# A change to a kernel

A Trainium2 kernel in Tile. Each change is traced through the code before it is run; then its result is given, and at the end why.

## The inputs

The reference program's inputs, by name, type and shape:

~~~text
x: float32 [32, 64, 256]
cond_1024: float32 [32, 256]
L0_cond_Wx: float32 [256, 1024]
L0_cond_Wh: float32 [256, 1024]
L0_cond_b: float32 [1024]
L0_ffn_k0: bool [512, 1024]
L0_ffn_k1: bool [1024, 1024]
L0_ffn_k2: bool [1024, 256]
L0_ffn_s0: float32 []
L0_ffn_s1: float32 []
L0_ffn_s2: float32 []
~~~

## The kernel

This version passes the check below.

~~~python
from collections import deque
from contextlib import ExitStack
import concourse.bass as bass
import concourse.tile as tile
from concourse import mybir
from concourse.bass import ts
from concourse._compat import with_exitstack
F32 = mybir.dt.float32
F32R = mybir.dt.float32r
U8 = mybir.dt.uint8
AF = mybir.ActivationFunctionType
ALU = mybir.AluOpType
PSUM = bass.MemoryType.PSUM
@with_exitstack
def lstm_ffn(ctx: ExitStack, tc: tile.TileContext, x, cond, wx_d, wh_d, b_d, k0_d, k1_d, k2_d, s0_d, s1_d, s2_d, out):
    nc = tc.nc
    P = 128
    N, T, D = x.shape
    H = cond.shape[1]
    G = 4 * H
    NQ = 4
    HQ = H // NQ
    F0 = k0_d.shape[1]
    F1 = k1_d.shape[1]
    FC0, FC1 = F0 // P, F1 // P
    NM = G // P
    SB = 16
    NB = T // SB
    TB = SB * N
    SH = 4
    PER_STEP = 12
    const = ctx.enter_context(tc.tile_pool(name="const", bufs=1))
    xpool = ctx.enter_context(tc.tile_pool(name="x", bufs=4))
    gpool = ctx.enter_context(tc.tile_pool(name="xg", bufs=NB))
    apool = ctx.enter_context(tc.tile_pool(name="act", bufs=22))
    hpool = ctx.enter_context(tc.tile_pool(name="hist", bufs=2))
    cell = ctx.enter_context(tc.tile_pool(name="cell", bufs=2))
    opool = ctx.enter_context(tc.tile_pool(name="o", bufs=2))
    upool = ctx.enter_context(tc.tile_pool(name="bits", bufs=4))
    ps_g = ctx.enter_context(tc.tile_pool(name="ps_g", bufs=2, space=PSUM))
    ps_f = ctx.enter_context(tc.tile_pool(name="ps_f", bufs=4, space=PSUM))
    ps_o = ctx.enter_context(tc.tile_pool(name="ps_o", bufs=2, space=PSUM))
    ctx.enter_context(tc.manual_schedule())
    def act(shape, dtype, name):
        return apool.tile(shape, dtype, tag="act", name=name)
    xq = {}
    def load_x(i, half, engines):
        t = xq[i, half] = xpool.tile([P, SB // 2, HQ], F32, tag="x", name=f"x{i}_{half}")
        t0 = i * SB + half * (SB // 2)
        for q in range(NQ):
            engines[q % len(engines)].dma_start(
                out=t[q * N : (q + 1) * N], in_=x[:, t0 : t0 + SB // 2, ts(q, HQ)]
            )
    wx_rows = wx_d.rearrange("(q b j) g -> q j b g", q=NQ, b=2)
    wxf = []
    def load_wx(g, engine):
        t = act([P, 2, H], F32, f"wx{g}")
        for q in range(NQ):
            engine.dma_start(out=t[q * 32 : (q + 1) * 32], in_=wx_rows[q, :, :, ts(g, H)])
        wxf.append(t)
    load_wx(0, nc.gpsimd)
    load_x(0, 0, [nc.sync])
    load_x(0, 1, [nc.scalar, nc.sync])
    for g in range(1, 4):
        load_wx(g, nc.scalar)
    b_raw = const.tile([P, 32], F32, name="b_raw")
    nc.vector.memset(b_raw, 0.0)
    b_rows = b_d.rearrange("(g q b j) -> q g b j", g=4, q=NQ, b=2)
    for q in range(NQ):
        nc.gpsimd.dma_start(out=b_raw[q * 32 : q * 32 + NM], in_=b_rows[q])
    bias = const.tile([P, 32], F32, name="bias")
    load_x(1, 0, [nc.sync])
    load_x(1, 1, [nc.sync])
    h_first = const.tile([P, HQ], F32, name="h_first")
    for q in range(NQ):
        nc.gpsimd.dma_start(out=h_first[q * N : (q + 1) * N, :], in_=cond[:, ts(q, HQ)])
    wh = const.tile([P, 2, G], F32, name="wh")
    wh_rows = wh_d.rearrange("(q b j) g -> q j b g", q=NQ, b=2)
    for q in range(NQ):
        nc.sync.dma_start(out=wh[q * 32 : (q + 1) * 32], in_=wh_rows[q])
    scales = []
    for i, s_d in enumerate((s0_d, s1_d, s2_d)):
        s = const.tile([P, 1], F32, name=f"s{i}")
        nc.gpsimd.dma_start(out=s, in_=s_d.partition_broadcast(P))
        scales.append(s)
    sgn2, nsgn2, nsgn = [], [], []
    for i, s in enumerate(scales[:2]):
        g2 = const.tile([P, 1], F32, name=f"sgn2_{i}")
        nc.gpsimd.tensor_scalar(g2, s, 0.0, 4.0, ALU.is_ge, ALU.mult)
        nc.gpsimd.tensor_scalar(g2, g2, -2.0, 0.0, ALU.add, ALU.add)
        gn2 = const.tile([P, 1], F32, name=f"nsgn2_{i}")
        nc.gpsimd.tensor_scalar(gn2, g2, -1.0, 0.0, ALU.mult, ALU.add)
        gn = const.tile([P, 1], F32, name=f"nsgn_{i}")
        nc.gpsimd.tensor_scalar(gn, g2, -0.5, 0.0, ALU.mult, ALU.add)
        sgn2.append(g2)
        nsgn2.append(gn2)
        nsgn.append(gn)
    total = const.tile([P, 1], F32, name="total")
    nc.gpsimd.tensor_tensor(total, scales[0], sgn2[0], ALU.mult)
    nc.gpsimd.tensor_tensor(total, total, scales[1], ALU.mult)
    nc.gpsimd.tensor_tensor(total, total, sgn2[1], ALU.mult)
    nc.gpsimd.tensor_tensor(total, total, scales[2], ALU.mult)
    w0 = const.tile([P, 2, F0], F32R, name="w0")
    w1 = const.tile([P, FC0, F1], F32R, name="w1")
    w2 = const.tile([P, 2, FC1, P], F32R, name="w2")
    minus1 = const.tile([P, 1], F32, name="minus1")
    nc.gpsimd.memset(minus1, -1.0)
    k0_rows = k0_d.rearrange("(s q b j) g -> s b q j g", s=2, q=NQ, b=2)
    k1_rows = k1_d.rearrange("(k p) f -> k p f", p=P)
    k2_rows = k2_d.rearrange("(k p) f -> p k f", p=P)
    bits = {}
    def load_bits(i):
        if i >= 4 + FC0 + 2:
            return
        t = bits[i] = upool.tile([P, 1024], U8, tag="bits", name=f"bits{i}")
        if i < 4:
            for q in range(NQ):
                nc.sync.dma_start(out=t[q * 32 : (q + 1) * 32], in_=k0_rows[i % 2, i // 2, q])
        elif i < 4 + FC0:
            nc.sync.dma_start(out=t, in_=k1_rows[i - 4])
        else:
            nc.sync.dma_start(out=t.rearrange("p (k f) -> p k f", k=4), in_=k2_rows[:, ts(i - 4 - FC0, 4), :])
    def make_w0(k):
        for half in range(2):
            cols = ts(half, F0 // 2)
            tmp = act([P, F0 // 2], F32, f"w0t{k}{half}")
            nc.scalar.activation(tmp, bits[2 * k][:, cols], AF.Identity, scale=sgn2[0])
            nc.vector.scalar_tensor_tensor(
                w0[:, k, cols], bits[2 * k + 1][:, cols], nsgn2[0], tmp, ALU.mult, ALU.add
            )
            if half:
                load_bits(2 * k + 4)
                load_bits(2 * k + 5)
            yield
    def make_w1(k):
        nc.scalar.activation(w1[:, k, :], bits[4 + k], AF.Identity, bias=nsgn[1], scale=sgn2[1])
        load_bits(8 + k)
        yield
    def make_w2(k):
        for m in range(2):
            nc.scalar.activation(
                w2[:, m, ts(k, 4)].rearrange("p k (q j) -> p k q j", q=NQ),
                bits[4 + FC0 + k].rearrange("p (k q m j) -> p m k q j", k=4, q=NQ, m=2)[:, m],
                AF.Identity,
                bias=minus1,
                scale=2.0,
            )
            yield
    wxh, wxl = [], []
    def split_wx(g):
        hi = act([P, 2, 2, P], F32R, f"wxh{g}")
        lo = act([P, 2, 2, P], F32R, f"wxl{g}")
        for k in range(2):
            src = wxf[g][:, k, :].rearrange("p (q b j) -> p b q j", q=NQ, b=2)
            nc.scalar.copy(hi[:, k].rearrange("p b (q j) -> p b q j", q=NQ), src)
            nc.vector.tensor_tensor(
                lo[:, k].rearrange("p b (q j) -> p b q j", q=NQ),
                src,
                hi[:, k].rearrange("p b (q j) -> p b q j", q=NQ),
                ALU.subtract,
            )
        wxh.append(hi)
        wxl.append(lo)
    xT = {}
    def split_x(i):
        parts = [(act([P, TB], F32R, f"xh{i}_{k}"), act([P, TB], F32R, f"xl{i}_{k}")) for k in range(2)]
        xT[i] = parts
        for half in range(2):
            full = act([P, SB // 2, 2, N], F32, f"xT{i}_{half}")
            nc.vector.transpose(
                full.rearrange("p t b n -> p (t b n)"), xq[i, half].rearrange("p t j -> p (t j)")
            )
            for k in range(2):
                hi, lo = (p[:, ts(half, TB // 2)].rearrange("p (t n) -> p t n", n=N) for p in parts[k])
                nc.scalar.copy(hi, full[:, :, k, :])
                nc.vector.tensor_tensor(lo, full[:, :, k, :], hi, ALU.subtract)
            yield
    xg = {}
    def x_block(i):
        out_t = xg[i] = gpool.tile([P, SB, G // NQ], F32, tag="xg", name=f"xg{i}")
        for m in range(NM):
            g, b = divmod(m, 2)
            p = ps_f.tile([P, TB], F32, tag="pf", name=f"px{i}_{m}")
            n = 0
            for k in range(2):
                xh, xl = xT[i][k]
                for w, a in ((wxh, xh), (wxh, xl), (wxl, xh), (wxl, xl)):
                    nc.tensor.matmul(p, w[g][:, k, b, :], a, start=(n == 0), stop=(n == 7))
                    n += 1
                    if n < 8:
                        yield
            tmp = act([P, TB], F32, f"xb{i}_{m}")
            nc.scalar.activation(tmp, p, AF.Identity, bias=bias[:, m : m + 1])
            nc.vector.transpose(out_t[:, :, ts(m, 32)], tmp.rearrange("p (t n) -> p t n", n=N))
            yield
    wh_q = wh.rearrange("p k (g q j) -> p k q g j", g=4, q=NQ)
    hist, hparts = {}, {}
    def gates_from_h(t, hT):
        g = ps_g.tile([P, 4, HQ], F32, tag="gates", name=f"gates{t}")
        for k in range(2):
            for q in range(NQ):
                nc.tensor.matmul(
                    g[q * N : (q + 1) * N],
                    hT[:, k, :],
                    wh_q[:, k, q],
                    start=(k == 0),
                    stop=(k == 1),
                    skip_group_check=True,
                )
        return g
    def cell_step(t, g, c):
        a = cell.tile([P, 4, HQ], F32, tag="a", name=f"a{t}")
        nc.vector.tensor_tensor(
            a.rearrange("p g j -> p (g j)"), g.rearrange("p g j -> p (g j)"), xg[t // SB][:, t % SB, :], ALU.add
        )
        sig = cell.tile([P, 3, HQ], F32, tag="sig", name=f"sig{t}")
        nc.scalar.activation(sig, a[:, 0:3, :], AF.Sigmoid)
        cand = cell.tile([P, HQ], F32, tag="cand", name=f"cand{t}")
        nc.scalar.activation(cand, a[:, 3, :], AF.Tanh)
        kept = cell.tile([P, HQ], F32, tag="kept", name=f"kept{t}")
        nc.vector.tensor_mul(kept, sig[:, 1, :], c)
        new = cell.tile([P, HQ], F32, tag="new", name=f"new{t}")
        nc.vector.tensor_mul(new, sig[:, 0, :], cand)
        c = cell.tile([P, HQ], F32, tag="c", name=f"c{t}")
        nc.vector.tensor_add(c, kept, new)
        th = cell.tile([P, HQ], F32, tag="th", name=f"th{t}")
        nc.scalar.activation(th, c, AF.Tanh)
        h = cell.tile([P, HQ], F32, tag="h", name=f"h{t}")
        nc.vector.tensor_mul(h, sig[:, 2, :], th)
        i, s = divmod(t, SH)
        if s == 0:
            hist[i] = hpool.tile([P, 2, SH * N], F32, tag="hist", name=f"hist{i}")
        hT = hist[i][:, :, ts(s, N)]
        nc.vector.transpose(hT, h.rearrange("p (b j) -> p b j", b=2))
        return c, hT
    def split_h(i):
        b, s = divmod(i, SB // SH)
        if s == 0:
            hparts[b] = (
                hpool.tile([P, 2, TB], F32R, tag="hhi", name=f"hhi{b}"),
                hpool.tile([P, 2, TB], F32R, tag="hlo", name=f"hlo{b}"),
            )
        hi, lo = (p[:, :, ts(s, SH * N)] for p in hparts[b])
        full = hist.pop(i)
        nc.scalar.copy(hi, full)
        nc.vector.tensor_tensor(lo, full, hi, ALU.subtract)
    def evict(p, name):
        hi, lo = act([P, TB], F32R, f"{name}h"), act([P, TB], F32R, f"{name}l")
        nc.scalar.activation(hi, p, AF.Relu)
        nc.vector.scalar_tensor_tensor(lo, p, 0.0, hi, ALU.max, ALU.subtract)
        return hi, lo
    def ffn_block(b):
        hi, lo = hparts.pop(b)
        a0 = []
        for m in range(FC0):
            p = ps_f.tile([P, TB], F32, tag="pf", name=f"p0_{b}_{m}")
            for n, (k, a) in enumerate(((0, hi), (0, lo), (1, hi), (1, lo))):
                nc.tensor.matmul(p, w0[:, k, ts(m, P)], a[:, k, :], start=(n == 0), stop=(n == 3))
                if n < 3:
                    yield
            a0.append(evict(p, f"a0_{b}_{m}"))
            yield
        for half in range(2):
            load_x(b, half, [nc.sync])
        po = [ps_o.tile([P, TB], F32, tag="po", name=f"po{b}_{m}") for m in range(2)]
        a1 = {}
        def layer2(k):
            for m in range(2):
                for n in range(2):
                    nc.tensor.matmul(
                        po[m],
                        w2[:, m, k],
                        a1[k][n],
                        start=(k == 0 and n == 0),
                        stop=(k == FC1 - 1 and n == 1),
                    )
                    yield
            del a1[k]
        p1 = {}
        order = [(m, k) for ks in (range(0, 6), range(6, FC0)) for m in (0, 1) for k in ks]
        order += [(m, k) for m in range(2, FC1) for k in range(FC0)]
        for m, k in order:
            if k == 0:
                p1[m] = ps_f.tile([P, TB], F32, tag="pf", name=f"p1_{b}_{m}")
            for n in range(2):
                nc.tensor.matmul(
                    p1[m],
                    w1[:, k, ts(m, P)],
                    a0[k][n],
                    start=(k == 0 and n == 0),
                    stop=(k == FC0 - 1 and n == 1),
                )
                if not (k == FC0 - 1 and n == 1):
                    yield
            if k == FC0 - 1:
                a1[m] = evict(p1.pop(m), f"a1_{b}_{m}")
                yield
                if m >= 2:
                    yield from layer2(m - 2)
        yield from layer2(FC1 - 2)
        yield from layer2(FC1 - 1)
        for half in range(2):
            o = opool.tile([P, SB // 2, 2, 32], F32, tag="o", name=f"o{b}_{half}")
            for m in range(2):
                nc.vector.transpose(
                    o[:, :, m, :], po[m][:, ts(half, TB // 2)].rearrange("p (t n) -> p t n", n=N)
                )
            o = o.rearrange("p t m j -> p t (m j)")
            nc.vector.scalar_tensor_tensor(o, o, total, xq[b, half], ALU.mult, ALU.add)
            t0 = b * SB + half * (SB // 2)
            for q in range(NQ):
                nc.sync.dma_start(out=out[:, t0 : t0 + SB // 2, ts(q, HQ)], in_=o[q * N : (q + 1) * N])
    warm = const.tile([P, 2], F32, name="warm")
    nc.vector.memset(warm, 0.0)
    nc.scalar.activation(warm[:, 1:], warm[:, :1], AF.Sigmoid)
    split0 = split_x(0)
    next(split0)
    split_wx(0)
    next(split0)
    for _ in split0:
        pass
    nc.vector.transpose(bias, b_raw)
    hT = const.tile([P, 2, N], F32, name="hT_first")
    c = cell.tile([P, HQ], F32, tag="c", name="c_first")
    nc.vector.memset(c, 0.0)
    for n, _ in enumerate(x_block(0)):
        if n % 16 == 4 and n < 48:
            split_wx(n // 16 + 1)
        if n == 55:
            for _ in split_x(1):
                pass
    nc.vector.transpose(hT, h_first.rearrange("p (b j) -> p b j", b=2))
    def fill():
        for i in range(1, NB):
            yield from x_block(i)
        for b in range(NB):
            yield from ffn_block(b)
    def chores():
        load_x(2, 0, [nc.sync])
        load_x(2, 1, [nc.sync])
        for i in range(4):
            load_bits(i)
        yield
        yield
        yield
        yield
        yield from split_x(2)
        for k in range(2):
            yield from make_w0(k)
        load_x(3, 0, [nc.sync])
        load_x(3, 1, [nc.sync])
        for k in range(4):
            yield from make_w1(k)
        yield from split_x(3)
        for k in range(4, FC0):
            yield from make_w1(k)
        for k in range(2):
            yield from make_w2(k)
    work, chore = fill(), chores()
    for _ in range(8):
        next(work)
    for t in range(T):
        g = gates_from_h(t, hT)
        c, hT = cell_step(t, g, c)
        if t % SH == 0 and t:
            split_h(t // SH - 1)
        quota = 11 if t <= SB else PER_STEP
        for n in range(quota):
            if n in (3, 9):
                next(chore, None)
            next(work, None)
    split_h(T // SH - 1)
    for _ in work:
        pass
_INS = [
    "x", "cond_1024", "L0_cond_Wx", "L0_cond_Wh", "L0_cond_b",
    "L0_ffn_k0", "L0_ffn_k1", "L0_ffn_k2", "L0_ffn_s0", "L0_ffn_s1", "L0_ffn_s2",
]
def kernel(**inputs):
    import numpy as _np
    import concourse.bacc as _bacc
    import concourse.tile as _tile
    from concourse import mybir as _mybir
    from concourse.bass_utils import run_bass_kernel_spmd as _run
    nc = _bacc.Bacc("TRN2", target_bir_lowering=False, num_devices=1)
    arrays, args = {}, []
    for name in _INS:
        a = _np.ascontiguousarray(inputs[name])
        arrays[f"in_{name}_dram"] = a
        args.append(nc.dram_tensor(f"in_{name}_dram", a.shape, _mybir.dt.from_np(a.dtype), kind="ExternalInput").ap())
    x = inputs["x"]
    args.append(nc.dram_tensor("out_dram", x.shape, _mybir.dt.float32, kind="ExternalOutput").ap())
    with _tile.TileContext(nc) as tc:
        lstm_ffn(tc, *args)
    r = _run(nc, [arrays], core_ids=[0])
    return r.results[0]["out_dram"]
~~~

## The check

Each version is built for the chip and then run in the instruction-level simulator with its race detector on. The run must end, and the outputs must be finite and agree with the reference within bounds. A version can fail by a data race, a semaphore race, a deadlock, NaN or inf, wrong values, a read of memory that it has not written, or a refusal by the build. The simulator fills memory that was never written with NaN and refuses most reads of bytes that still belong to an earlier tile. Tile gives a tile its slot at its first write; tiles of one tag take their slots in the order in which the code first writes them, while other ready work may be reordered; a deadlock over slots is found when the kernel is built.

## Change 1, to the kernel above

~~~diff
--- before.py
+++ after.py
@@ -29,6 +29,7 @@
     TB = SB * N
     SH = 4
     PER_STEP = 12
+    LAG = SB + 1
     const = ctx.enter_context(tc.tile_pool(name="const", bufs=1))
     xpool = ctx.enter_context(tc.tile_pool(name="x", bufs=4))
     gpool = ctx.enter_context(tc.tile_pool(name="xg", bufs=NB))
@@ -53,24 +54,30 @@
             )
     wx_rows = wx_d.rearrange("(q b j) g -> q j b g", q=NQ, b=2)
     wxf = []
-    def load_wx(g, engine):
+    def load_wx(g, engines):
         t = act([P, 2, H], F32, f"wx{g}")
         for q in range(NQ):
-            engine.dma_start(out=t[q * 32 : (q + 1) * 32], in_=wx_rows[q, :, :, ts(g, H)])
+            engines[q % len(engines)].dma_start(out=t[q * 32 : (q + 1) * 32], in_=wx_rows[q, :, :, ts(g, H)])
         wxf.append(t)
-    load_wx(0, nc.gpsimd)
-    load_x(0, 0, [nc.sync])
-    load_x(0, 1, [nc.scalar, nc.sync])
-    for g in range(1, 4):
-        load_wx(g, nc.scalar)
     b_raw = const.tile([P, 32], F32, name="b_raw")
     nc.vector.memset(b_raw, 0.0)
+    warm = const.tile([P, 2], F32, name="warm")
+    nc.vector.memset(warm, 0.0)
+    load_wx(0, [nc.gpsimd])
+    load_x(0, 0, [nc.sync, nc.scalar])
+    load_x(0, 1, [nc.sync, nc.scalar])
+    nc.scalar.activation(warm[:, 1:], warm[:, :1], AF.Sigmoid)
     b_rows = b_d.rearrange("(g q b j) -> q g b j", g=4, q=NQ, b=2)
     for q in range(NQ):
         nc.gpsimd.dma_start(out=b_raw[q * 32 : q * 32 + NM], in_=b_rows[q])
     bias = const.tile([P, 32], F32, name="bias")
-    load_x(1, 0, [nc.sync])
-    load_x(1, 1, [nc.sync])
+    for g in range(1, 4):
+        load_wx(g, [nc.sync])
+    scales = []
+    for i, s_d in enumerate((s0_d, s1_d, s2_d)):
+        s = const.tile([P, 1], F32, name=f"s{i}")
+        nc.gpsimd.dma_start(out=s, in_=s_d.partition_broadcast(P))
+        scales.append(s)
     h_first = const.tile([P, HQ], F32, name="h_first")
     for q in range(NQ):
         nc.gpsimd.dma_start(out=h_first[q * N : (q + 1) * N, :], in_=cond[:, ts(q, HQ)])
@@ -78,11 +85,6 @@
     wh_rows = wh_d.rearrange("(q b j) g -> q j b g", q=NQ, b=2)
     for q in range(NQ):
         nc.sync.dma_start(out=wh[q * 32 : (q + 1) * 32], in_=wh_rows[q])
-    scales = []
-    for i, s_d in enumerate((s0_d, s1_d, s2_d)):
-        s = const.tile([P, 1], F32, name=f"s{i}")
-        nc.gpsimd.dma_start(out=s, in_=s_d.partition_broadcast(P))
-        scales.append(s)
     sgn2, nsgn2, nsgn = [], [], []
     for i, s in enumerate(scales[:2]):
         g2 = const.tile([P, 1], F32, name=f"sgn2_{i}")
@@ -120,18 +122,16 @@
             nc.sync.dma_start(out=t, in_=k1_rows[i - 4])
         else:
             nc.sync.dma_start(out=t.rearrange("p (k f) -> p k f", k=4), in_=k2_rows[:, ts(i - 4 - FC0, 4), :])
-    def make_w0(k):
-        for half in range(2):
-            cols = ts(half, F0 // 2)
-            tmp = act([P, F0 // 2], F32, f"w0t{k}{half}")
-            nc.scalar.activation(tmp, bits[2 * k][:, cols], AF.Identity, scale=sgn2[0])
-            nc.vector.scalar_tensor_tensor(
-                w0[:, k, cols], bits[2 * k + 1][:, cols], nsgn2[0], tmp, ALU.mult, ALU.add
-            )
-            if half:
-                load_bits(2 * k + 4)
-                load_bits(2 * k + 5)
-            yield
+    def make_w0(k, half):
+        cols = ts(half, F0 // 2)
+        tmp = act([P, F0 // 2], F32, f"w0t{k}{half}")
+        nc.scalar.activation(tmp, bits[2 * k][:, cols], AF.Identity, scale=sgn2[0])
+        nc.vector.scalar_tensor_tensor(
+            w0[:, k, cols], bits[2 * k + 1][:, cols], nsgn2[0], tmp, ALU.mult, ALU.add
+        )
+        if half:
+            load_bits(2 * k + 4)
+            load_bits(2 * k + 5)
     def make_w1(k):
         nc.scalar.activation(w1[:, k, :], bits[4 + k], AF.Identity, bias=nsgn[1], scale=sgn2[1])
         load_bits(8 + k)
@@ -146,53 +146,52 @@
                 scale=2.0,
             )
             yield
-    wxh, wxl = [], []
-    def split_wx(g):
-        hi = act([P, 2, 2, P], F32R, f"wxh{g}")
-        lo = act([P, 2, 2, P], F32R, f"wxl{g}")
+    xT = {}
+    def turn_x(i, half):
+        full = act([P, SB // 2, 2, N], F32, f"xT{i}_{half}")
+        nc.vector.transpose(
+            full.rearrange("p t b n -> p (t b n)"), xq[i, half].rearrange("p t j -> p (t j)")
+        )
+        xT[i, half] = full
+    wx = []
+    def order_wx(g):
+        t = act([P, 2, 2, P], F32, f"wxo{g}")
         for k in range(2):
-            src = wxf[g][:, k, :].rearrange("p (q b j) -> p b q j", q=NQ, b=2)
-            nc.scalar.copy(hi[:, k].rearrange("p b (q j) -> p b q j", q=NQ), src)
-            nc.vector.tensor_tensor(
-                lo[:, k].rearrange("p b (q j) -> p b q j", q=NQ),
-                src,
-                hi[:, k].rearrange("p b (q j) -> p b q j", q=NQ),
-                ALU.subtract,
-            )
-        wxh.append(hi)
-        wxl.append(lo)
-    xT = {}
-    def split_x(i):
-        parts = [(act([P, TB], F32R, f"xh{i}_{k}"), act([P, TB], F32R, f"xl{i}_{k}")) for k in range(2)]
-        xT[i] = parts
-        for half in range(2):
-            full = act([P, SB // 2, 2, N], F32, f"xT{i}_{half}")
-            nc.vector.transpose(
-                full.rearrange("p t b n -> p (t b n)"), xq[i, half].rearrange("p t j -> p (t j)")
-            )
-            for k in range(2):
-                hi, lo = (p[:, ts(half, TB // 2)].rearrange("p (t n) -> p t n", n=N) for p in parts[k])
-                nc.scalar.copy(hi, full[:, :, k, :])
-                nc.vector.tensor_tensor(lo, full[:, :, k, :], hi, ALU.subtract)
-            yield
+            nc.scalar.copy(
+                t[:, k].rearrange("p b (q j) -> p b q j", q=NQ),
+                wxf[g][:, k, :].rearrange("p (q b j) -> p b q j", q=NQ, b=2),
+            )
+        wx.append(t)
     xg = {}
     def x_block(i):
         out_t = xg[i] = gpool.tile([P, SB, G // NQ], F32, tag="xg", name=f"xg{i}")
         for m in range(NM):
             g, b = divmod(m, 2)
-            p = ps_f.tile([P, TB], F32, tag="pf", name=f"px{i}_{m}")
-            n = 0
-            for k in range(2):
-                xh, xl = xT[i][k]
-                for w, a in ((wxh, xh), (wxh, xl), (wxl, xh), (wxl, xl)):
-                    nc.tensor.matmul(p, w[g][:, k, b, :], a, start=(n == 0), stop=(n == 7))
-                    n += 1
-                    if n < 8:
-                        yield
+            p = ps_f.tile([P, 2, SB // 2, N], F32, tag="pf", name=f"px{i}_{m}")
+            for half in range(2):
+                for k in range(2):
+                    nc.tensor.matmul(
+                        p[:, half], wx[g][:, k, b, :], xT[i, half][:, :, k, :], start=(k == 0), stop=(k == 1), skip_group_check=True
+                    )
+                    if not (half and k):
+                        yield 2
             tmp = act([P, TB], F32, f"xb{i}_{m}")
-            nc.scalar.activation(tmp, p, AF.Identity, bias=bias[:, m : m + 1])
-            nc.vector.transpose(out_t[:, :, ts(m, 32)], tmp.rearrange("p (t n) -> p t n", n=N))
-            yield
+            nc.scalar.activation(
+                tmp, p.rearrange("p h t n -> p (h t n)"), AF.Identity, bias=bias[:, m : m + 1]
+            )
+            on_vector(
+                lambda out_t=out_t, m=m, tmp=tmp: nc.vector.transpose(
+                    out_t[:, :, ts(m, 32)], tmp.rearrange("p (t n) -> p t n", n=N)
+                )
+            )
+            yield 2
+    vector_queue = deque()
+    def on_vector(f):
+        vector_queue.append(f)
+    def flush_vector(n=None):
+        while vector_queue and n != 0:
+            vector_queue.popleft()()
+            n = None if n is None else n - 1
     wh_q = wh.rearrange("p k (g q j) -> p k q g j", g=4, q=NQ)
     hist, hparts = {}, {}
     def gates_from_h(t, hT):
@@ -213,6 +212,7 @@
         nc.vector.tensor_tensor(
             a.rearrange("p g j -> p (g j)"), g.rearrange("p g j -> p (g j)"), xg[t // SB][:, t % SB, :], ALU.add
         )
+        flush_vector()
         sig = cell.tile([P, 3, HQ], F32, tag="sig", name=f"sig{t}")
         nc.scalar.activation(sig, a[:, 0:3, :], AF.Sigmoid)
         cand = cell.tile([P, HQ], F32, tag="cand", name=f"cand{t}")
@@ -247,8 +247,23 @@
     def evict(p, name):
         hi, lo = act([P, TB], F32R, f"{name}h"), act([P, TB], F32R, f"{name}l")
         nc.scalar.activation(hi, p, AF.Relu)
-        nc.vector.scalar_tensor_tensor(lo, p, 0.0, hi, ALU.max, ALU.subtract)
+        on_vector(lambda: nc.vector.scalar_tensor_tensor(lo, p, 0.0, hi, ALU.max, ALU.subtract))
         return hi, lo
+    def output(b, po, parts, engines):
+        n = SB // parts
+        for part in range(parts):
+            o = opool.tile([P, n, 2, 32], F32, tag="o", name=f"o{b}_{part}")
+            for m in range(2):
+                nc.vector.transpose(o[:, :, m, :], po[m][:, ts(part, n * N)].rearrange("p (t n) -> p t n", n=N))
+                yield
+            o = o.rearrange("p t m j -> p t (m j)")
+            s0 = part * n % (SB // 2)
+            res = xq[b, part * 2 // parts][:, s0 : s0 + n]
+            nc.vector.scalar_tensor_tensor(o, o, total, res, ALU.mult, ALU.add)
+            t0 = b * SB + part * n
+            for q in range(NQ):
+                engines[q % len(engines)].dma_start(out=out[:, t0 : t0 + n, ts(q, HQ)], in_=o[q * N : (q + 1) * N])
+            yield
     def ffn_block(b):
         hi, lo = hparts.pop(b)
         a0 = []
@@ -257,25 +272,28 @@
             for n, (k, a) in enumerate(((0, hi), (0, lo), (1, hi), (1, lo))):
                 nc.tensor.matmul(p, w0[:, k, ts(m, P)], a[:, k, :], start=(n == 0), stop=(n == 3))
                 if n < 3:
-                    yield
+                    yield 1
             a0.append(evict(p, f"a0_{b}_{m}"))
-            yield
+            yield 1
+        flush_vector()
         for half in range(2):
             load_x(b, half, [nc.sync])
         po = [ps_o.tile([P, TB], F32, tag="po", name=f"po{b}_{m}") for m in range(2)]
         a1 = {}
-        def layer2(k):
+        def layer2(ks):
             for m in range(2):
-                for n in range(2):
-                    nc.tensor.matmul(
-                        po[m],
-                        w2[:, m, k],
-                        a1[k][n],
-                        start=(k == 0 and n == 0),
-                        stop=(k == FC1 - 1 and n == 1),
-                    )
-                    yield
-            del a1[k]
+                for k in ks:
+                    for n in range(2):
+                        nc.tensor.matmul(
+                            po[m],
+                            w2[:, m, k],
+                            a1[k][n],
+                            start=(k == 0 and n == 0),
+                            stop=(k == FC1 - 1 and n == 1),
+                        )
+                        yield 1
+            for k in ks:
+                del a1[k]
         p1 = {}
         order = [(m, k) for ks in (range(0, 6), range(6, FC0)) for m in (0, 1) for k in ks]
         order += [(m, k) for m in range(2, FC1) for k in range(FC0)]
@@ -291,44 +309,44 @@
                     stop=(k == FC0 - 1 and n == 1),
                 )
                 if not (k == FC0 - 1 and n == 1):
-                    yield
+                    yield 1
             if k == FC0 - 1:
+                flush_vector()
                 a1[m] = evict(p1.pop(m), f"a1_{b}_{m}")
-                yield
-                if m >= 2:
-                    yield from layer2(m - 2)
-        yield from layer2(FC1 - 2)
-        yield from layer2(FC1 - 1)
-        for half in range(2):
-            o = opool.tile([P, SB // 2, 2, 32], F32, tag="o", name=f"o{b}_{half}")
-            for m in range(2):
-                nc.vector.transpose(
-                    o[:, :, m, :], po[m][:, ts(half, TB // 2)].rearrange("p (t n) -> p t n", n=N)
-                )
-            o = o.rearrange("p t m j -> p t (m j)")
-            nc.vector.scalar_tensor_tensor(o, o, total, xq[b, half], ALU.mult, ALU.add)
-            t0 = b * SB + half * (SB // 2)
-            for q in range(NQ):
-                nc.sync.dma_start(out=out[:, t0 : t0 + SB // 2, ts(q, HQ)], in_=o[q * N : (q + 1) * N])
-    warm = const.tile([P, 2], F32, name="warm")
-    nc.vector.memset(warm, 0.0)
-    nc.scalar.activation(warm[:, 1:], warm[:, :1], AF.Sigmoid)
-    split0 = split_x(0)
-    next(split0)
-    split_wx(0)
-    next(split0)
-    for _ in split0:
-        pass
+                yield 1
+                if m >= 2 and m < FC1 - 1:
+                    yield from layer2([m - 2])
+        yield from layer2([FC1 - 3])
+        yield from layer2([FC1 - 2])
+        flush_vector()
+        yield from layer2([FC1 - 1])
+        if b < NB - 1:
+            outputs.append(output(b, po, 2, [nc.sync]))
+        else:
+            for _ in output(b, po, 4, [nc.sync, nc.scalar]):
+                pass
+    outputs = deque()
+    turn_x(0, 0)
     nc.vector.transpose(bias, b_raw)
+    turn_x(0, 1)
+    order_wx(0)
+    order_wx(1)
+    for i in range(4):
+        load_bits(i)
+    load_x(1, 0, [nc.sync])
+    load_x(1, 1, [nc.sync])
     hT = const.tile([P, 2, N], F32, name="hT_first")
     c = cell.tile([P, HQ], F32, tag="c", name="c_first")
     nc.vector.memset(c, 0.0)
     for n, _ in enumerate(x_block(0)):
-        if n % 16 == 4 and n < 48:
-            split_wx(n // 16 + 1)
-        if n == 55:
-            for _ in split_x(1):
-                pass
+        if n % 4 == 3:
+            flush_vector()
+            if n // 4 in (0, 2):
+                order_wx(2 + n // 8)
+            if n // 4 in (3, 4, 5, 6):
+                make_w0(*divmod(n // 4 - 3, 2))
+    turn_x(1, 0)
+    turn_x(1, 1)
     nc.vector.transpose(hT, h_first.rearrange("p (b j) -> p b j", b=2))
     def fill():
         for i in range(1, NB):
@@ -338,40 +356,45 @@
     def chores():
         load_x(2, 0, [nc.sync])
         load_x(2, 1, [nc.sync])
-        for i in range(4):
-            load_bits(i)
+        yield from make_w1(0)
+        yield from make_w1(1)
+        turn_x(2, 0)
         yield
+        turn_x(2, 1)
         yield
-        yield
-        yield
-        yield from split_x(2)
-        for k in range(2):
-            yield from make_w0(k)
         load_x(3, 0, [nc.sync])
         load_x(3, 1, [nc.sync])
-        for k in range(4):
+        for k in range(2, 5):
             yield from make_w1(k)
-        yield from split_x(3)
-        for k in range(4, FC0):
+        turn_x(3, 0)
+        yield
+        turn_x(3, 1)
+        yield
+        for k in range(5, FC0):
             yield from make_w1(k)
         for k in range(2):
             yield from make_w2(k)
     work, chore = fill(), chores()
-    for _ in range(8):
-        next(work)
+    first = (NB - 1) * NM * 8
+    done = 0
     for t in range(T):
         g = gates_from_h(t, hT)
         c, hT = cell_step(t, g, c)
-        if t % SH == 0 and t:
-            split_h(t // SH - 1)
-        quota = 11 if t <= SB else PER_STEP
-        for n in range(quota):
-            if n in (3, 9):
-                next(chore, None)
-            next(work, None)
-    split_h(T // SH - 1)
+        next(chore, None)
+        if outputs and next(outputs[0], "end") == "end":
+            outputs.popleft()
+        goal = (t + 1) * first // LAG if t < LAG else first + (t + 1 - LAG) * PER_STEP
+        while done < goal:
+            done += next(work)
+            if len(vector_queue) > 1:
+                flush_vector(1)
+        if t % SH == SH - 1:
+            split_h(t // SH)
     for _ in work:
-        pass
+        flush_vector()
+    while outputs:
+        for _ in outputs.popleft():
+            pass
 _INS = [
     "x", "cond_1024", "L0_cond_Wx", "L0_cond_Wh", "L0_cond_b",
     "L0_ffn_k0", "L0_ffn_k1", "L0_ffn_k2", "L0_ffn_s0", "L0_ffn_s1", "L0_ffn_s2",
~~~

### Trace

1. The diff in order.
   - `LAG = SB + 1` sets a new pacing.
   - `load_wx` takes an engine list. The startup loads (`wx`, `x`, bias, scales, `warm`) are reordered across the queues.
   - `make_w0` becomes a plain function per half (tag `act`, `bits` slots).
   - `split_wx`/`split_x` become `order_wx`/`turn_x`, which keep fp32 tiles.
   - `x_block` uses fp32 matmuls into `p[:, half]`, one bank of tag `pf`, and its transpose goes through `on_vector`.
   - `cell_step` flushes the queue after the `a` add, and `evict` defers `lo`.
   - `output` is a new generator (tags `po`, `o`, `x`). `ffn_block` appends it to `outputs` for b < 3 and runs it inline for b = 3.
   - `layer2` takes a list and its last calls move.
   - The startup, `chores`, the main loop and the tail are rewritten.

2. Shapes. `upool` tiles of 1024 columns and `ts(i - 4 - FC0, 4)` over two tiles give FC0 = FC1 = 8. Four 32-row groups filling 128 partitions give N = 32. The four 32-partition groups with two 32-wide blocks each give H = 256 and HQ = 64, so G = 1024, NM = 8 and TB = 512. `turn_x` is called only for blocks 0 to 3 while `fill` runs `range(1, NB)`, and the passing code also splits only blocks 0 to 3. So NB = 4 and T = 64.

3. Startup. Does every operand exist before use? `order_wx(0)` and `order_wx(1)` precede `x_block(0)`. At n = 3 comes `order_wx(2)` and at n = 11 `order_wx(3)`. m = 4 is first traced after n = 15 and m = 6 after n = 23, so both are in time. `make_w0` runs at n = 15, 19, 23, 27 with (0,0), (0,1), (1,0), (1,1). Bits 0 to 3 are loaded beforehand, and bits 4 to 7 follow each finished half pair into freed slots. The last n is 31, and 31 % 4 == 3 flushes, so xg0 is whole before t = 0.

4. PSUM in `x_block`. One `pf` bank holds halves 0 and 1, 256 fp32 columns each. Does the second `start` destroy half 0? Half 0 is finished (k = 0, 1) before half 1 starts. The Trainium skill's page "PSUM — Partial Sum Buffer" says a first matmul clears bits, not data, over the bank. Nothing accumulates into half 0 afterwards, so its sums stay. The moving operand and the output are `[P,8,32]`, the inputs are fp32 by fp32, and TensorE writes PSUM.

5. Deferred transposes against the `a` add, which precedes `flush_vector()` in `cell_step`. `first` = 3·8·8 = 192, and the goal is (t+1)·192//17. xg1 needs 64 units, passed at t = 5 (goal 67). xg2 needs 128, passed at t = 11 (goal 135). xg3 reaches 192 at t = 16. They are first read at t = 16, 32 and 48, with many flushes between. `turn_x(2, ·)` comes at t = 2, 3 and is wanted at t = 5. `turn_x(3, ·)` comes at t = 7, 8 and is wanted at t = 11.

6. Chores against the FFN. w1 columns are made at t = 0, 1, 4, 5, 6, 9, 10, 11, and w2 at t = 12 to 15. Block 0 of the FFN starts at t = 17. Bits 12 and 13 are loaded by `make_w1(4)` and `make_w1(5)`. The histories of block b are all split by t = 16b + 15, before FFN block b starts at t = 17 + 16b.

7. Deferred `lo` tiles. Layer 1 reads `a0[k][1]` after the `flush_vector()` that follows layer 0. `a1[m]` lo is flushed at the next m, before `layer2` reaches it; `a1[7]` is flushed just before `layer2([FC1 - 1])`. The lambda captures one `evict` call's own locals, so no late binding occurs. Tag `act` holds 16 a0 tiles plus at most a1 of m-2, m-1 and m, six tiles: 22 of 22, and each later first write waits only on earlier-traced readers. At m = 7 the tiles 5, 6, 7 are again six.

8. `po` slots, bufs = 2, two tiles per block, so both slots belong to one block. Block b+1 cannot write `po` until `output(b)` has read it. Layer 0 takes 32 units, m = 0, 1, 2 take 48, so `layer2([0])` begins at unit 81. For b = 0: FFN block 0 ends at 384 units, at t = 32. The first `next(work)` of t = 33 appends `output(0)`, which is advanced at t = 34 to 38 for its four transposes (yields 1, 2, 4, 5). Block 1's unit 81 falls in t = 39 (units 73 to 84). It closes by one step. Block 2 begins at t = 49 and reaches the same point at t = 55, with `output(1)` read by t = 54.

9. Does the same hold for b = 2? Block 2 covers units 576 to 768. The last step, t = 63, has goal 192 + (64 - 17)·12 = 756. The loop ends with 12 units of block 2 left, so `outputs.append(output(2, ...))` has not happened inside the `for t` loop.

10. The tail: `for _ in work:` then only `flush_vector()`. It finishes block 2, appends `output(2)`, and runs straight on through block 3 without ever advancing `outputs`. Block 3's `layer2([0])` makes the first write of `po3_0`. Both `po` slots are held by `po2_0` and `po2_1`, whose only readers are the transposes in `output(2)`. Those are traced after `work` is exhausted, in `while outputs:`.

11. Can the readers run ahead? The kernel is under `tc.manual_schedule()`, so VectorE keeps the written order. Before `output(2)`'s transposes VectorE has block 3's inline `output(3, ...)`, which transposes `po3_0`. That needs the po3 matmuls, which need the slot released by `output(2)`. The chain is po3 matmul → release of po2 → transpose of po2 → transpose of po3 → po3 matmul: a closed cycle with no schedule out of it. In the old code each output was traced inline before the next block, so no such edge existed.

12. The `x` tag: `load_x(3, ·)` in block 3 takes the slots of the reloaded x1, whose reads end with `output(1)` near t = 56. No second cycle there. `load_x(2, ·)` at t = 49 follows `output(0)`.

13. Weighing: startup order, deferred vector work and the shared bank all close. The `po` handover closes for blocks 0 and 1 and fails for block 2 into block 3, certainly and independent of timing. The forecast is a slot deadlock on tag `po`, found when the kernel is built.

Verdict before the run: it deadlocks (chance of passing: 4 in 100).

### Result

The version deadlocked.

~~~text
DeadlockException: Deadlock detected!
Tile po3_0_3243 (needed by I-3308, InstMatmult from kernel.py::287) is waiting for a slot of tag 'po' of pool 'ps_o' (bufs=2); all of that tag's slots are held by po2_0_2621, po2_1_2622.
If the tiles on a line above must be live at the same time, raise bufs= for their tag or give some of them another tag.
  line 416, in kernel: with _tile.TileContext(nc) as tc:
~~~

## Trying a fix

Steps 9 to 11 found this fault. The message's `po3_0` is block 3's first layer-2 output, and `po2_0` and `po2_1` fill `bufs=2`. The tail must trace `output(2)` before that matmul; advancing `outputs` in the tail keeps the deferral.

~~~diff
--- before.py
+++ after.py
@@ -393,4 +393,6 @@
     for _ in work:
         flush_vector()
+        if outputs and next(outputs[0], "end") == "end":
+            outputs.popleft()
     while outputs:
         for _ in outputs.popleft():
~~~

`output(2)` is appended during the `next` that yields block 3's first unit. Its six yields and its end then take seven passes of the tail, long before unit 81 writes `po3_0`, so both slots are released by earlier-written readers. Its `o` tiles precede those of `output(3)`, and its `x` reads precede the reload for block 3. The remaining risk is a fault behind the deadlock, in the four-part last output or in the numbers. Chance of passing: 88 in 100.

The patched version passed the check.

The pass confirms that `output(2)` now releases both `po` slots in time. It does not show the fp32 matmuls or deferred `lo` writes sound apart from this check, and the patched version was not run on a chip. The patch cures the fault and gives up no part of the change. `while outputs:` now finds nothing left. Running `output` inline for b = 2 as well would also mend the order, but lose that block's deferral.

## Why change 1 failed

The deciding rule is that, when all slots of its tag are held, a tile waits until a holder's last access is done, and that this deadlocks where that access, here a read, stands behind work that needs the new tile; the message reports the wait and names the two holders. Before the change, `ffn_block` wrote its output transposes inline, so every reader of one block's `po` tiles stood ahead of the next block's first write, in the step loop and in the tail alike. That VectorE keeps its written order is read from `tc.manual_schedule()`.

On a chip. The build stops while the instructions are being ordered, so no program exists and nothing reaches a chip.

The trace in hindsight. The forecast was right and by the real cause; steps 9 to 11 decided it. Step 12 holds a false number: it says "`load_x(2, ·)` at t = 49". Block 2 starts at t = 49, but the load follows its 32 layer 0 units, and unit 33 falls in t = 51. The load still follows `output(0)`, so the closure stands. The deadlock by itself did not settle all of steps 3 to 7. That `po2_0` and `po2_1` hold the slots agrees with step 8, since blocks 1 and 2 had received theirs. The patched version leaves the lines they trace unchanged and passed. The reading that `manual_schedule` keeps VectorE in written order is an inference.

To carry over. When a PSUM evacuation moves from inline code into a queue drained by a paced loop, count whether the last deferred reader is traced before the next tile of that tag is first written, in the tail after the loop as well as in the loop. Where no other slot of the tag can come free and `tc.manual_schedule()` keeps the written order, a reader that is traced later deadlocks if it stands on its engine behind work that needs the new tile.
